# A change to a kernel

A Trainium2 kernel in raw Bass. Each change is traced through the code before it is run; then its result is given, and at the end why.

## The inputs

The reference program's inputs, by name, type and shape:

~~~text
x: float32 [8, 100, 128]
ctx_1024: float32 [8, 1444, 128]
L0_xattn_enc_in_w: float32 [384, 128]
L0_xattn_enc_in_b: float32 [384]
L0_xattn_enc_out_w: float32 [128, 128]
L0_xattn_enc_out_b: float32 [128]
L0_xattn_enc_ff1_w: float32 [512, 128]
L0_xattn_enc_ff1_b: float32 [512]
L0_xattn_enc_ff2_w: float32 [128, 512]
L0_xattn_enc_ff2_b: float32 [128]
L0_xattn_enc_n1_s: float32 [128]
L0_xattn_enc_n1_b: float32 [128]
L0_xattn_enc_n2_s: float32 [128]
L0_xattn_enc_n2_b: float32 [128]
L0_xattn_enc_rel: float32 [256, 16]
L0_xattn_dec_sa_in_w: float32 [384, 128]
L0_xattn_dec_sa_in_b: float32 [384]
L0_xattn_dec_sa_out_w: float32 [128, 128]
L0_xattn_dec_sa_out_b: float32 [128]
L0_xattn_dec_ca_in_w: float32 [384, 128]
L0_xattn_dec_ca_in_b: float32 [384]
L0_xattn_dec_ca_out_w: float32 [128, 128]
L0_xattn_dec_ca_out_b: float32 [128]
L0_xattn_dec_ff1_w: float32 [512, 128]
L0_xattn_dec_ff1_b: float32 [512]
L0_xattn_dec_ff2_w: float32 [128, 512]
L0_xattn_dec_ff2_b: float32 [128]
L0_xattn_dec_n1_s: float32 [128]
L0_xattn_dec_n1_b: float32 [128]
L0_xattn_dec_n2_s: float32 [128]
L0_xattn_dec_n2_b: float32 [128]
L0_xattn_dec_n3_s: float32 [128]
L0_xattn_dec_n3_b: float32 [128]
L0_xattn_dec_rel_self: float32 [256, 16]
L0_xattn_dec_rel_cross: float32 [256, 16]
L1_xattn_in_proj_w: float32 [384, 128]
L1_xattn_in_proj_b: float32 [384]
L1_xattn_out_w: float32 [128, 128]
L1_xattn_out_b: float32 [128]
L1_xattn_score_w: float32 [1, 128]
L1_xattn_score_b: float32 [1]
~~~

## The kernel

This version passes the check below. Parts that the changes do not touch are left out, as marked.

~~~python
import concourse.bass as bass
from concourse import mybir
from contextlib import ExitStack
B, T, Q, D, H, HD = 8, 1444, 100, 128, 16, 8
TOPK = 10
KT, NT = 121, 12
LAST = T - KT * (NT - 1)
CH, NC = 4 * KT, 3
CW = [CH, CH, T - 2 * CH]
QC, NQ = T // 4, 4
MD = 128
HALO = MD - 2
NPROD = 9 * HD
NSTEP = 3 * NT
ROWS = NPROD + NSTEP + 3
SUB = 32
BW = SUB + 2 * HALO
# ... lines 18 to 37 left out
GLEN = SW + KT - 1
RLEN = BW + SUB
G0 = STRIP0 + KT - 1
DTS = dict(fp32=mybir.dt.float32, bf16=mybir.dt.bfloat16, fp32r=mybir.dt.float32r)
class Mem:
    pass
def hinted_loop(nc, eng, start, end):
    return nc.Fori(start, end, engines=[eng.engine], hint_back_edge=True)
def setup_phase(nc, m):
    fp32, bf16 = DTS["fp32"], DTS["bf16"]
    ALU, ACT = mybir.AluOpType, mybir.ActivationFunctionType
    ctx = ExitStack()
    with ctx:
        sb = lambda name, shape, dt: ctx.enter_context(nc.sbuf_tensor(name, shape, dt))
        sem = lambda name: nc.alloc_semaphore(name)
        band = sb("band", [128, H, BW], fp32)
        rest = sb("rest", [128, H, BW], fp32)
        piece = [sb(f"band_piece{s}", [128, H, BW], bf16) for s in range(3)]
        left = sb("left", [128, H], fp32)
# ... lines 57 to 138 left out
    ctx = ExitStack()
    with ctx:
        sb = lambda name, shape, dt: ctx.enter_context(nc.sbuf_tensor(name, shape, dt))
        x = sb("x", [128, NC, CH], fp32)
        xc = sb("xc", [128, NC, CH], fp32)
        sq = sb("sq", [128, NC, CH], fp32)
        sd = sb("sd", [128, NC, CH], fp32)
# ... lines 146 to 216 left out
            def load(b):
                for c in range(NC):
                    n, w = b * NC + c, CW[c]
                    pool.wait_ge(centred, slot_free(n))
                    pool.dma_start(x[:, c, 0:w], m.inputs["ctx"][b, :, CH * c:CH * c + w]).then_inc(x_in[c], 16)
# ... lines 222 to 329 left out
SLOTS = 4
# ... lines 331 to 344 left out
def wait_alone(eng, signal, value, passed):
    eng.wait_ge(signal, value)
    eng.sem_inc(passed, 1)
def rows_of(t):
    return KT if t < NT - 1 else LAST
def strips_of(rows):
    return [(SUB * i, min(SUB, rows - SUB * i)) for i in range(4)]
def attention_phase(nc, m):
    fp32, bf16 = DTS["fp32"], DTS["bf16"]
    ALU, ACT, AX = mybir.AluOpType, mybir.ActivationFunctionType, mybir.AxisListType
    ctx = ExitStack()
    with ctx:
        sb = lambda name, shape, dt: ctx.enter_context(nc.sbuf_tensor(name, shape, dt))
        sem = lambda name: nc.alloc_semaphore(name)
        queries = [sb(f"queries{j}", [ROWS, KT * NT], bf16) for j in range(SLOTS)]
        keys = [sb(f"keys{j}", [ROWS, T], bf16) for j in range(SLOTS)]
# ... lines 361 to 363 left out
        ident3 = sb("ident3", [3 * SUB, SUB], bf16)
# ... lines 365 to 368 left out
        shift = sb("shift", [KT, NT], fp32)
        shift_rest = sb("shift_rest", [KT, NT], fp32)
        pieces = sb("pieces", [128, 3, 32], bf16)
# ... lines 372 to 377 left out
        loaded = [sem(f"a_loaded{j}") for j in range(SLOTS)]
# ... lines 379 to 383 left out
        scored = sem("a_scored")
        maxed = sem("a_maxed")
        lowered = sem("a_lowered")
        split_step = sem("a_split_step")
# ... lines 388 to 391 left out
        exp_out = sem("a_exp_out")
        multiplied = sem("a_multiplied")
        unit_done = sem("a_unit_done")
        copied = sem("a_copied")
        passed = {e: sem(f"a_passed_{e}") for e in ("pool", "sp", "dve")}
# ... lines 397 to 421 left out
            def load(u, h, b, j):
                wait_alone(pool, unit_done, u + 1, passed["pool"])
                first = h * HD
                for s in range(3):
                    src = m.d_qp[b, s:s + 1, bass.ds(first, HD), :].to_broadcast([3, HD, T])
                    pool.dma_start(queries[j][24 * s:24 * s + 24, 0:T], src).then_inc(loaded[j], 16)
                    pool.dma_start(keys[j][24 * s:24 * s + 24, :], m.d_kp[b, :, bass.ds(first, HD), :]).then_inc(loaded[j], 16)
                pool.dma_start(keys[j][NPROD:NPROD + NSTEP, :], m.d_step[bass.ds(h, 1), :, :].rearrange("o r t -> (o r) t")).then_inc(loaded[j], 16)
                pool.dma_start(band[j][:, :, :], m.d_band[bass.ds(h, 1), :, :, :].rearrange("o r i w -> (o r) i w")).then_inc(loaded[j], 16)
                pool.dma_start(v_in[j][:, :], m.d_v[b, bass.ds(h, 1), :, :].rearrange("o p x -> (o p) x")).then_inc(loaded[j], 16)
# ... lines 432 to 517 left out
            def maximum(u, j, i, ns):
                for n in ns:
                    t, half = n // NH, n % NH
                    rows = rows_of(t)
                    x0 = HALF * half - KT * t + STRIP0
                    wait_alone(dve, scored, u * NA + n + 1, passed["dve"])
                    block_ps = a_ps[0:rows, 2 * half:2 * half + 2, 0:KC]
                    nc.vector.tensor_tensor_reduce(
                        out=block_ps, in0=block_ps, in1=strip[i][0:rows, x0:x0 + HALF].rearrange("p (c x) -> p c x", c=2), scale=1.0, scalar=-3e38,
                        op0=ALU.add, op1=ALU.max, accum_out=tops[j % 2][0:rows, t, half:half + 1]).then_inc(maxed, 1)
# ... lines 528 to 631 left out
        def _(act):
# ... lines 633 to 636 left out
            def exponentiate(u, ts):
                for t in ts:
                    rows = rows_of(t)
# ... lines 640 to 648 left out
            def unit(u, i):
# ... lines 650 to 658 left out
def context_phase(nc, m):
    fp32, bf16 = DTS["fp32"], DTS["bf16"]
    ALU, ACT = mybir.AluOpType, mybir.ActivationFunctionType
    ctx = ExitStack()
    with ctx:
        sb = lambda name, shape, dt: ctx.enter_context(nc.sbuf_tensor(name, shape, dt))
        sem = lambda name: nc.alloc_semaphore(name)
        den = sb("den", [B * H, T], fp32)
        x, att, inv, x1, xc, sq, sd, xn, kc, kl = (sb(f"c_{n}", [128, NC, CH], fp32) for n in ("x", "att", "inv", "x1", "xc", "sq", "sd", "xn", "kc", "kl"))
# ... lines 668 to 675 left out
        passed = sem("c_passed")
        loaded, x_loaded, kl_st, kc_st, vl_st, vc_st = ([sem(f"c_{n}{c}") for c in range(NC)] for n in ("loaded", "x_loaded", "kl_st", "kc_st", "vl_st", "vc_st"))
        block = ctx.enter_context(nc.Block())
        @block.sync
        def _(sp):
# ... lines 681 to 686 left out
            with hinted_loop(nc, sp, 0, B) as b:
# ... lines 688 to 692 left out
                for store, ready, src, dst in ((vl_st, vl_out, vl, m.d_vl), (vc_st, vc_out, vc, m.d_vc)):
                    for c in range(NC):
                        n = b * NC + c
                        sp.wait_ge(ready, done(n))
                        part = src[:, c, :, :, :].rearrange("p t g x -> p t (g x)") if src is vc else src[:, c, :, :]
# ... lines 698 to 725 left out
        def _(pe):
            for s in (proj, mean, var, f2_mm, kl_mm, kc_mm, vl_mm, vc_mm):
                pe.sem_inc(s, NC)
            def keys_values(b, chunks, src, k_name, v_name, ready, k_mm, v_mm, k_free, v_free):
                for c in chunks:
# ... lines 731 to 737 left out
                    for t in range(4):
                        rows = min(KT, w - KT * t)
# ... lines 740 to 778 left out
        def _(act):
# ... lines 780 to 782 left out
            def keys_values(b, chunks, k, v, k_name, k_mm, v_mm, k_out, v_out, k_st, v_st):
                for c in chunks:
# ... lines 785 to 790 left out
                    full = w // KT
# ... lines 792 to 818 left out
        def _(dve):
# ... lines 820 to 825 left out
            with hinted_loop(nc, dve, 0, B) as b:
# ... lines 827 to 837 left out
                for c in range(NC):
                    n, w = b * NC + c, CW[c]
                    dve.wait_ge(dev, done(n))
                    nc.vector.reciprocal(sd[:, c, 0:w], sd[:, c, 0:w]).then_inc(recip, 1)
                    dve.wait_ge(recip, done(n))
                    nc.vector.tensor_tensor(xc[:, c, 0:w], xc[:, c, 0:w], sd[:, c, 0:w], ALU.mult).then_inc(scaled, 1)
                for c in range(NC):
                    n, w = b * NC + c, CW[c]
                    dve.wait_ge(f2_mm, done(n))
                    nc.vector.scalar_tensor_tensor(out=x1[:, c, 0:w], in0=f2_ps[:, 0:w], scalar=m.column("e_b2"), in1=x1[:, c, 0:w], op0=ALU.add, op1=ALU.add).then_inc(mem, 1)
NB = 2
# ... lines 849 to 861 stand in the diff
                pe.wait_ge(src_ready, i + 1)
            self.nc.tensor.matmul(mean_ps[i][:, 0:HW], self.m.mean_w[:, :], src[:, i, :], start=True, stop=True).then_inc(self.mean, 1)
        for i in range(NB):
            pe.wait_ge(self.squared, i + 1)
            self.nc.tensor.matmul(var_ps[i][:, 0:HW], self.m.mean_w[:, :], self.sq[:, i, :], start=True, stop=True).then_inc(self.var, 1)
    def vector(self, dve, src, mean_ps):
        ALU = mybir.AluOpType
        for i in range(NB):
            dve.wait_ge(self.mean, i + 1)
            self.nc.vector.tensor_tensor(self.xc[:, i, :], src[:, i, :], mean_ps[i][:, 0:HW], ALU.subtract).then_inc(self.centred, 1)
        for i in range(NB):
            dve.wait_ge(self.dev, i + 1)
            self.nc.vector.reciprocal(self.sd[:, i, :], self.sd[:, i, :]).then_inc(self.recip, 1)
            dve.wait_ge(self.recip, i + 1)
            self.nc.vector.tensor_tensor(self.xc[:, i, :], self.xc[:, i, :], self.sd[:, i, :], ALU.mult).then_inc(self.scaled, 1)
    def gpsimd(self, pool):
        for i in range(NB):
            pool.wait_ge(self.centred, i + 1)
            self.nc.gpsimd.tensor_tensor(self.sq[:, i, :], self.xc[:, i, :], self.xc[:, i, :], mybir.AluOpType.mult).then_inc(self.squared, 1)
    def scalar(self, act, var_ps):
        ACT = mybir.ActivationFunctionType
        for i in range(NB):
            act.wait_ge(self.var, i + 1)
            self.nc.scalar.activation(self.sd[:, i, :], var_ps[i][:, 0:HW], ACT.Sqrt, bias=self.m.eps[:, 0:1]).then_inc(self.dev, 1)
        for i in range(NB):
            act.wait_ge(self.scaled, i + 1)
            self.nc.scalar.activation(self.out[:, i, :], self.xc[:, i, :], ACT.Identity, scale=self.m.column(self.scale), bias=self.m.column(self.shift)).then_inc(self.normed, 1)
def target_self_phase(nc, m):
    fp32 = DTS["fp32"]
    ALU, ACT, AX = mybir.AluOpType, mybir.ActivationFunctionType, mybir.AxisListType
    ctx = ExitStack()
    with ctx:
        sb = lambda name, shape: ctx.enter_context(nc.sbuf_tensor(f"s_{name}", shape, fp32))
        sem = lambda name: nc.alloc_semaphore(f"s_{name}")
# ... lines 896 to 902 stand in the diff
        top, total = sb("top", [Q, H]), sb("total", [Q, H])
# ... lines 904 to 910 stand in the diff
             "inverted", "turned_mm", "turned_out", "averaged", "scaled", "biased_o", "back", "att_out", "proj", "y_out", "cq_mm", "cq_out"))
        passed = {e: sem(f"passed_{e}") for e in ("pool", "dve", "act")}
        block = ctx.enter_context(nc.Block())
        mean_ps, var_ps = [bank[:, i, :] for i in (0, 1)], [bank[:, i, :] for i in (2, 3)]
        def in_pairs(eng, step):
            with hinted_loop(nc, eng, 0, B // 2 - 1) as pair:
# ... lines 917 to 920 left out
        @block.sync
        def _(sp):
            for i in range(NB):
# ... lines 924 to 929 stand in the diff
                pe.sem_inc(s, LEAD)
            pe.sem_inc(turned_mm, 2 * LEAD)
            pe.wait_ge(y_in, 32)
            n1.tensor(pe, m.y, None, mean_ps, var_ps)
            for i in range(NB):
                pe.wait_ge(n1.normed, i + 1)
                nc.tensor.matmul(bank[:, 4 + i, 0:HW], m.weight("s_q"), n1.out[:, i, :], start=True, stop=True).then_inc(q_mm, 1)
# ... lines 937 to 945 left out
            def scores(b, i):
                pe.wait_ge(gathered, b * 3 + 3 + LEAD)
                pe.wait_ge(biased_s, b * 4 + LEAD)
                for h in range(H):
                    last = nc.tensor.matmul(bank[0:Q, h // 4, Q * (h % 4):Q * (h % 4) + Q], qhs[i][:, h, :], kbs[i][:, :], start=True, stop=True)
                    if h % 4 == 3:
                        last.then_inc(scored, 1)
# ... lines 953 to 975 left out
            for i in range(NB):
                pe.wait_ge(n2.normed, i + 1)
                nc.tensor.matmul(bank[:, 6 + i, 0:HW], m.weight("c_q"), n2.out[:, i, :], start=True, stop=True).then_inc(cq_mm, 1)
        @block.gpsimd
        def _(pool):
            for s in (gathered,):
                pool.sem_inc(s, LEAD)
            n1.gpsimd(pool)
# ... lines 984 to 996 stand in the diff
            for s in (expd, turned_out):
                act.sem_inc(s, LEAD)
            n1.scalar(act, var_ps)
            for i in range(NB):
                act.wait_ge(k_mm, i + 1)
                nc.scalar.activation(k[:, 4 * i:4 * i + 4, :].rearrange("p b x -> p (b x)"), bank[:, 6 + i, 0:HW], ACT.Identity, bias=m.column("s_bk")).then_inc(k_out, 1)
# ... lines 1003 to 1016 left out
        def _(dve):
# ... lines 1018 to 1059 left out
            for i in range(NB):
                dve.wait_ge(cq_mm, i + 1)
                nc.vector.tensor_scalar(m.cq[:, 4 * i:4 * i + 4, :].rearrange("p b x -> p (b x)"), bank[:, 6 + i, 0:HW], m.column("c_bq"), SCALE, ALU.add, ALU.mult).then_inc(cq_out, 1)
XSLOTS = 3
PAIR = 2 * HD + 1
GROUPS = 4
GHEADS = H // GROUPS
X0, XC = 482, 481
TURNS = 2 * KT + Q - 1
# ... lines 1069 to 1111 stand in the diff
        def place_turn(v):
            return place(v + 1, 0, GROUPS if v + 1 < B else 0)
        def place_sums(b):
            return place(b + LAG, 0, GROUPS if b + LAG < B else 0) + (1 if b + LAG <= B else 0)
        @block.sync
        def _(sp):
            def load(b):
                if b >= XSLOTS:
                    sp.wait_ge(scored, 2 * NT * (b - XSLOTS + 1))
                sp.dma_start(keys[b % XSLOTS][:, :], m.d_kc[b, :, :]).then_inc(loaded[b % XSLOTS], 16)
            def load_values(b):
# ... lines 1123 to 1138 stand in the diff
            load(2)
            for b in range(XSLOTS, B):
                load(b)
                load_values(b - 1)
            load_values(B - 1)
            sp.wait_ge(sel_in, 16)
        @block.gpsimd
        def _(pool):
            def mask_queries(b):
                if b >= XSLOTS:
# ... lines 1149 to 1170 stand in the diff
            def next_bank(n):
                if n >= BANKS:
                    pe.wait_ge(emptied, n - BANKS + 1)
                return n % BANKS
            def maximum(v, t, groups):
                k, c = t // 3, t % 3
                if t == 0:
                    pe.wait_ge(loaded[v % XSLOTS], 16 * (v // XSLOTS + 1))
                    pe.wait_ge(masked, v + 1)
                lo, w = (0, X0) if c == 0 else (X0 + XC * (c - 1), XC)
                for g in groups:
                    bank = next_bank(place(v, t, g))
# ... lines 1183 to 1193 stand in the diff
                last.then_inc(full, 1)
            def specials(v):
                if v and v <= B:
                    turn(v - 1)
                if v >= LAG:
                    add_up(v - LAG)
            def scores(b, t, half):
                j, n, rows = b % XSLOTS, NT * b + t, rows_of(t)
                groups = range(2 * half, 2 * half + 2)
                if t == 0:
# ... lines 1204 to 1223 stand in the diff
                pe.wait_ge(exp_out, 2 * n + 2)
                if t == 0:
                    pe.wait_ge(v_loaded[b % 2], 16 * (b // 2 + 1))
                    if b:
                        pe.wait_ge(copied, b)
                for r in range(2):
                    for i in range(4):
                        p = 4 * r + i
# ... lines 1232 to 1241 stand in the diff
                ahead = n + AHEAD
# ... lines 1243 to 1264 stand in the diff
                    act.wait_ge(full, place_sums(b - 2) + 1)
                nc.scalar.activation(kept[b % 2][:, :], o_ps[:, 0:4 * Q], ACT.Copy).then_inc(copied, 1)
            for n in range(B * NT):
                rows = rows_of(n % NT)
                if n >= 2:
                    act.wait_ge(multiplied, n - 1)
                for i in range(2):
                    act.wait_ge(scored, 2 * n + i + 1)
                    nc.scalar.activation(probs[n % 2][0:rows, 2 * i:2 * i + 2, :], s_ps[0:rows, 2 * i:2 * i + 2, 0:GHEADS * Q], ACT.Exp).then_inc(exp_out, 1)
                if n % NT == 1 and n > NT:
                    copy_result(n // NT - 1)
            copy_result(B - 1)
        @block.vector
# ... lines 1278 to 1296 stand in the diff
                                                       op0=ALU.add, op1=ALU.max, accum_out=tops[v % 2][:, h, 0:1]).then_inc(emptied, 1)
# ... lines 1298 to 1319 stand in the diff
            def finish(b):
                n = place_sums(b)
                dve.wait_ge(full, n + 1)
                nc.vector.reciprocal(inv[:, :], m_ps[:, n % BANKS, Q:2 * Q]).then_inc(inverted, 1)
                dve.wait_ge(inverted, b + 1)
                nc.vector.tensor_tensor(product[:, :], m_ps[:, n % BANKS, 0:Q], inv[:, :], ALU.mult).then_inc(emptied, 1)
                dve.wait_ge(emptied, n + 1)
                att = m.att[:, :, :].rearrange("p i x -> p (i x)")[:, Q * b:Q * b + Q]
                nc.vector.tensor_scalar(att, product[:, :], m.column("c_bv"), None, ALU.add).then_inc(att_out, 1)
            for v in range(B + LAG):
                if v < B:
                    maximum(v, 0)
                if v and v <= B:
                    turn(v - 1)
                if v >= LAG:
                    finish(v - LAG)
                if v < B:
# ... lines 1337 to 1342 stand in the diff
    ctx = ExitStack()
    with ctx:
        sb = lambda name, shape: ctx.enter_context(nc.sbuf_tensor(f"f_{name}", shape, fp32))
        sem = lambda name: nc.alloc_semaphore(f"f_{name}")
        hid = sb("hid", [128, NB, 4, HW])
# ... lines 1348 to 1352 left out
        before, slots = sb("before", [Q, Q]), sb("slots", [Q, TOPK])
        picked, tq = sb("picked", [128, B * TOPK]), sb("tq", [128, B, TOPK])
        bank = ctx.enter_context(nc.psum_tensor("f_bank", [128, 8, 512], fp32))
# ... lines 1356 to 1455 left out
GR = GH * TOPK
def last_attention_phase(nc, m):
    fp32 = DTS["fp32"]
    ALU, ACT, AX = mybir.AluOpType, mybir.ActivationFunctionType, mybir.AxisListType
    ctx = ExitStack()
    with ctx:
        sb = lambda name, shape: ctx.enter_context(nc.sbuf_tensor(f"l_{name}", shape, fp32))
        sem = lambda name: nc.alloc_semaphore(f"l_{name}")
        keys = [sb(f"keys{i}", [128, T]) for i in range(2)]
# ... lines 1465 to 1467 left out
        top, total = sb("top", [GR, 2]), sb("total", [GR, 2])
# ... lines 1469 to 1473 left out
        s_ps = ctx.enter_context(nc.psum_tensor("l_s_ps", [128, NQ, 512], fp32))
# ... lines 1475 to 1477 left out
        (const_in, gathered, scored, topped, expd, turned_mm, turned_out, averaged, inverted, masked, folded, joined_s, proj, rows_s, placed, out_s, out_st) = (sem(n) for n in (
            "const_in", "gathered", "scored", "topped", "expd", "turned_mm", "turned_out", "averaged", "inverted", "masked", "folded", "joined_s", "proj", "rows_s", "placed", "out_s", "out_st"))
        loaded = [sem(f"loaded{i}") for i in range(2)]
        passed = {e: sem(f"passed_{e}") for e in ("pool", "sp", "act", "dve")}
        block = ctx.enter_context(nc.Block())
        def steps(pair, last=False):
# ... lines 1484 to 1510 left out
        def _(pe):
# ... lines 1512 to 1514 left out
            def scores(b, i, g):
                n = b * 2 + g
                if g == 0:
                    pe.wait_ge(loaded[i], (b - i) * 16 + 32)
                    pe.wait_ge(gathered, b + 1 + LEAD)
                pe.wait_ge(expd, n + LEAD)
                for c in range(NQ):
                    last = nc.tensor.matmul(s_ps[0:GR, c, 0:QC], qh[i][:, GH * g:GH * g + GH, :].rearrange("p h r -> p (h r)"), keys[i][:, QC * c:QC * c + QC], start=True, stop=True)
                last.then_inc(scored, 1)
            def turn(n):
                pe.wait_ge(expd, n + 1 + LEAD)
                pe.wait_ge(turned_out, n + LEAD)
                for t in range(NT):
                    rows = rows_of(t)
                    last = nc.tensor.transpose(t_ps[0:rows, t // 6, GR * (t % 6):GR * (t % 6) + GR], probs[:, :, :].rearrange("p c x -> p (c x)")[:, KT * t:KT * t + rows], m.ident[0:GR, 0:GR])
                last.then_inc(turned_mm, 1)
            def average(i, n):
                pe.wait_ge(turned_out, n + 1 + LEAD)
                pe.wait_ge(masked, n + LEAD)
                for t in range(NT):
                    rows = rows_of(t)
# ... lines 1536 to 1585 left out
        def _(dve):
# ... lines 1587 to 1589 left out
            def maximum(b, i, g):
                dve.wait_ge(scored, b * 2 + g + 1 + LEAD)
                nc.vector.tensor_reduce(top[:, g:g + 1], s_ps[0:GR, :, 0:QC], AX.XY, ALU.max, negate=True).then_inc(topped, 1)
            def batches(pair, last=False):
                for b, i, g, ahead in steps(pair, last):
# ... lines 1595 to 1603 left out
                    if g:
# ... lines 1605 to 1607 left out
                        nc.vector.tensor_tensor(rows_out[:, bass.ds(b, 1), :].rearrange("p o x -> p (o x)"), j_ps[0:TOPK, 128:128 + D], m.row("t_bo")[0:TOPK, :], ALU.add).then_inc(rows_s, 1)
            maximum(0, 0, 0)
            with hinted_loop(nc, dve, 0, B // 2 - 1) as pair:
                batches(pair)
            batches(B // 2 - 1, last=True)
            for b in range(B):
# ... lines 1614 to 1620 stand in the diff
    m.inputs = inputs
    m.out = out
    def dram(name, shape, dt):
        return nc.dram_tensor(name, shape, dt, kind="Internal").ap()
    m.d_qp = dram("d_qp", (B, 3, D, T), bf16)
    m.d_kp = dram("d_kp", (B, 3, D, T), bf16)
# ... lines 1627 to 1633 left out
    m.d_kl, m.d_kc = (dram(n, (B, D, T), fp32) for n in ("d_kl", "d_kc"))
# ... lines 1635 to 1637 left out
    ctx = ExitStack()
    with ctx:
        sb = lambda name, shape, dt: ctx.enter_context(nc.sbuf_tensor(name, shape, dt))
# ... lines 1641 to 1643 left out
        m.ident = sb("ident", [128, 128], fp32)
# ... lines 1645 to 1647 left out
        m.left = sb("left_bias", [128, H], fp32)
        m.right = sb("right_bias", [128, H], fp32)
        m.head_mask = sb("head_mask", [128, H], fp32)
        m.score_b = sb("score_b", [1, 1], fp32)
        m.y = sb("y", [128, NB, HW], fp32)
        m.att = sb("att", [128, NB, HW], fp32)
# ... lines 1654 to 1664 left out
def lay_out(x):
# ... lines 1666 to 1675 left out
    two = lambda n: [g(n)[0:D], g(n)[D:2 * D]]
# ... lines 1677 to 1685 left out
    at = lambda p: np.where(p < 0, np.minimum(-p, MD - 1), np.minimum(p, MD - 1) + MD)
    rev = HALO + SUB - 1 - np.arange(RLEN)
    keys, part = np.arange(T), np.arange(128)
# ... lines 1689 to 1697 left out
    own = part[None, None, :] // HD == (8 * np.arange(2)[None, :, None] + group_row[:, None, None] // TOPK)
    cross_sel = np.zeros((128, 2, 4, 128), np.float32)
    for p in range(H // 2):
        for h in range(2):
            for d in range(HD):
                cross_sel[32 * (p % 4) + HD * h + d, 0, 2 * (p // 4) + h, HD * (2 * p + h) + d] = 1
# ... lines 1704 to 1710 stand in the diff
        "w": np.concatenate(w, 1), "vec": np.stack(vec, 1), "rowv": np.stack(rowv),
        "line": np.tile(g(e + "enc_rel")[at(pos)].T, (1, KT)), "rev": np.tile(g(e + "enc_rel")[at(rev)].T, (1, SUB)),
        "edge": np.stack([g(e + "enc_rel")[MD - 1], g(e + "enc_rel")[2 * MD - 1]]),
        "tile_ind": ind.astype(bf16), "q_steps": q_steps.astype(bf16),
        "ones3": np.ones((3, T), bf16), "ident3": np.tile(np.eye(SUB), (3, 1)).astype(bf16),
        "ident": np.eye(128, dtype=np.float32), "mean": np.full((128, 128), 1 / D, np.float32),
        "den_sel": (part[:, None] == part[None, :] // 32 * 32 + HD).astype(np.float32),
        "self_line": line("dec_rel_self", 2 * Q), "cross_line": line("dec_rel_cross", X0 + Q),
        "cross_turn": np.tile(g(e + "dec_rel_cross")[at(2 * KT - 1 - np.arange(TURNS))].T, (1, KT)),
# ... lines 1720 to 1724 left out
        "slots": np.tile(np.arange(TOPK, dtype=np.float32), (Q, 1)),
# ... lines 1726 to 1738 left out
~~~

## The check

Each version is built for the chip and then run in the instruction-level simulator with its race detector on. The run must end, and the outputs must be finite and agree with the reference within bounds. A version can fail by a data race, a semaphore race, a deadlock, NaN or inf, wrong values, a read of memory that it has not written, or a refusal by the build. The simulator fills memory that was never written with NaN and refuses most reads of bytes that still belong to an earlier tile.

## Change 1, to the kernel above

~~~diff
--- before.py
+++ after.py
@@ -849,13 +849,13 @@
 HW = B * Q // NB
 LEAD = 2
 class Norm:
-    def __init__(self, nc, ctx, m, tag, scale, shift):
+    def __init__(self, nc, ctx, m, tag, scale, shift, like=None):
         sem = lambda n: nc.alloc_semaphore(f"{tag}_{n}")
         self.nc, self.m, self.scale, self.shift = nc, m, scale, shift
         self.mean, self.centred, self.squared, self.var, self.dev, self.recip, self.scaled, self.normed = (
             sem(n) for n in ("mean", "centred", "squared", "var", "dev", "recip", "scaled", "normed"))
         sb = lambda n: ctx.enter_context(nc.sbuf_tensor(f"{tag}_{n}", [128, NB, HW], mybir.dt.float32))
-        self.xc, self.sq, self.sd, self.out = sb("xc"), sb("sq"), sb("sd"), sb("out")
+        self.xc, self.sq, self.sd, self.out = (like.xc, like.sq, like.sd, like.out) if like else (sb("xc"), sb("sq"), sb("sd"), sb("out"))
     def tensor(self, pe, src, src_ready, mean_ps, var_ps):
         for i in range(NB):
             if src_ready is not None:
@@ -896,7 +896,10 @@
         q, k = sb("q", [128, B, Q]), sb("k", [128, B, Q])
         v = sb("v", [Q, B, D])
         bias, mask = sb("bias", [Q, H, Q]), sb("mask", [Q, Q])
-        att = sb("att", [128, NB, HW])
+        att = m.att
+        raw = sb("raw", [KT, H * Q])
+        pieces = [ctx.enter_context(nc.sbuf_tensor(f"s_piece{p}", [KT, H * Q], DTS["bf16"])) for p in range(PIECES)]
+        x = m.cross
         qhs, kbs, vbs, probss = ([sb(f"{n}{i}", shape) for i in range(2)] for n, shape in (
             ("qh", [128, H, Q]), ("kb", [128, Q]), ("vb", [Q, D]), ("probs", [Q, H, Q])))
         turned = sb("turned", [Q, H, Q])
@@ -904,7 +907,7 @@
         out, biased = sb("o", [Q, D]), sb("biased", [Q, D])
         bank = ctx.enter_context(nc.psum_tensor("s_bank", [128, 8, 512], fp32))
         n1 = Norm(nc, ctx, m, "n1", "d_n1s", "d_n1b")
-        n2 = Norm(nc, ctx, m, "n2", "d_n2s", "d_n2b")
+        n2 = Norm(nc, ctx, m, "n2", "d_n2s", "d_n2b", like=n1)
         (y_in, const_in, masked, q_mm, k_mm, v_mm, q_out, k_out, v_out, gathered, scored, biased_s, topped, shifted, expd, summed,
          inverted, turned_mm, turned_out, averaged, scaled, biased_o, back, att_out, proj, y_out, cq_mm, cq_out) = (sem(n) for n in (
              "y_in", "const_in", "masked", "q_mm", "k_mm", "v_mm", "q_out", "k_out", "v_out", "gathered", "scored", "biased_s", "topped", "shifted", "expd", "summed",
@@ -924,6 +927,33 @@
                 sp.dma_start(m.y[:, i, :], m.inputs["tgt"][:, HW * i:HW * i + HW]).then_inc(y_in, 16)
             sp.dma_start(bias[:, :, :], bass.AP(m.inputs["self_line"].tensor, Q - 1, [[2 * Q - 1, Q], [Q * 2 * Q, H], [1, Q]])).then_inc(const_in, 16)
             sp.dma_start(mask[:, :], m.inputs["causal"]).then_inc(const_in, 16)
+            sp.dma_start(x.edge[:, :], m.inputs["cross_edge"].to_broadcast([128, H])).then_inc(x.const_in, 16)
+            sp.dma_start(x.masks[:, :, :], m.inputs["cross_masks"].rearrange("p (k h) -> p k h", k=2)).then_inc(x.const_in, 16)
+            sp.dma_start(x.ident3[:, :], m.inputs["ident3"]).then_inc(x.const_in, 16)
+            def load_bias(k):
+                src = bass.AP(m.inputs["cross_line"].tensor, k * Q * (X0 + Q) + Q - 1, [[X0 + Q - 1, Q], [GHEADS * Q * (X0 + Q), GROUPS], [1, X0]])
+                sp.dma_start(x.bias[:, k:H:GHEADS, :], src).then_inc(x.bias_in[k], 16)
+            def load_raw(t):
+                if t:
+                    sp.wait_ge(x.cut, PIECES * t)
+                src = bass.AP(m.inputs["cross_turn"].tensor, (1 - t) * KT + KT - 1, [[TURNS - 1, KT], [KT * TURNS, H], [1, Q]])
+                sp.dma_start(raw[:, :].rearrange("p (h x) -> p h x", h=H), src).then_inc(x.turn_in, 16)
+            def place_pieces(t):
+                for p in range(PIECES):
+                    if p == 0 and t == 0:
+                        sp.wait_ge(x.cleared, 1)
+                    sp.wait_ge(x.cut, PIECES * t + p + 1)
+                    for i, (a, w) in enumerate(strips_of(KT)):
+                        sp.dma_start(x.near[SUB * p:SUB * p + w, t, i, :], pieces[p][a:a + w, :]).then_inc(x.near_in, 16)
+            load_bias(0)
+            load_raw(0)
+            load_bias(1)
+            sp.dma_start(x.keys[:, :], m.d_kc[0, :, :]).then_inc(x.loaded, 16)
+            place_pieces(0)
+            load_raw(1)
+            load_bias(2)
+            load_bias(3)
+            place_pieces(1)
         @block.tensor
         def _(pe):
             for s in (scored, averaged, back):
@@ -984,13 +1014,53 @@
             pool.wait_ge(q_out, 2)
             pool.wait_ge(k_out, 2)
             pool.wait_ge(v_out, 2)
-            with hinted_loop(nc, pool, 0, B // 2) as pair:
-                for i in range(2):
-                    b = pair * 2 + i
-                    wait_alone(pool, averaged, b - 1 + LEAD, passed["pool"])
-                    nc.gpsimd.tensor_tensor(qhs[i][:, :, :], q[:, bass.ds(b, 1), :].to_broadcast([128, H, Q]), m.head_mask[:, :].unsqueeze(2).to_broadcast([128, H, Q]), ALU.mult).then_inc(gathered, 1)
-                    nc.gpsimd.tensor_copy(kbs[i][:, :], k[:, bass.ds(b, 1), :].rearrange("p o x -> p (o x)")).then_inc(gathered, 1)
-                    nc.gpsimd.tensor_copy(vbs[i][:, :], v[:, bass.ds(b, 1), :].rearrange("p o x -> p (o x)")).then_inc(gathered, 1)
+            def gather(b):
+                i = b % 2
+                pool.wait_ge(averaged, b - 1 + LEAD)
+                nc.gpsimd.tensor_tensor(qhs[i][:, :, :], q[:, b:b + 1, :].to_broadcast([128, H, Q]), m.head_mask[:, :].unsqueeze(2).to_broadcast([128, H, Q]), ALU.mult).then_inc(gathered, 1)
+                nc.gpsimd.tensor_copy(kbs[i][:, :], k[:, b, :]).then_inc(gathered, 1)
+                nc.gpsimd.tensor_copy(vbs[i][:, :], v[:, b, :]).then_inc(gathered, 1)
+            def lower_bias(k):
+                pool.wait_ge(x.const_in, 48)
+                pool.wait_ge(x.bias_in[k], 16)
+                part = x.bias[:, k:H:GHEADS, :]
+                nc.gpsimd.tensor_tensor(part, part, x.edge[0:Q, k:H:GHEADS].unsqueeze(2).to_broadcast([Q, GROUPS, X0]), ALU.subtract).then_inc(x.biased, 1)
+            def lower_raw(t):
+                pool.wait_ge(x.const_in, 48)
+                pool.wait_ge(x.turn_in, 16 * t + 16)
+                near = raw[:, :].rearrange("p (h x) -> p h x", h=H)
+                nc.gpsimd.tensor_tensor(near, near, x.edge[0:KT, :].unsqueeze(2).to_broadcast([KT, H, Q]), ALU.subtract).then_inc(x.split, 1)
+            def cut_first(t):
+                if t:
+                    pool.wait_ge(x.near_in, 16 * 4 * PIECES * t)
+                pool.wait_ge(x.split, 2 * t + 1)
+                nc.gpsimd.tensor_copy(pieces[0][:, :], raw[:, :]).then_inc(x.cut, 1)
+                pool.wait_ge(x.cut, PIECES * t + 1)
+                nc.gpsimd.tensor_tensor(raw[:, :], raw[:, :], pieces[0][:, :], ALU.subtract).then_inc(x.split, 1)
+            def cut_rest(t):
+                pool.wait_ge(x.split, 2 * t + 2)
+                nc.gpsimd.tensor_copy(pieces[1][:, :], raw[:, :]).then_inc(x.cut, 1)
+                pool.wait_ge(x.cut, PIECES * t + 2)
+                nc.gpsimd.tensor_tensor(pieces[2][:, :], raw[:, :], pieces[1][:, :], ALU.subtract).then_inc(x.cut, 1)
+            nc.gpsimd.memset(x.near[:, :, 3, :], 0.0).then_inc(x.cleared, 1)
+            gather(0)
+            gather(1)
+            lower_bias(0)
+            lower_raw(0)
+            gather(2)
+            cut_first(0)
+            gather(3)
+            cut_rest(0)
+            gather(4)
+            lower_bias(1)
+            lower_raw(1)
+            gather(5)
+            cut_first(1)
+            gather(6)
+            cut_rest(1)
+            gather(7)
+            lower_bias(2)
+            lower_bias(3)
             n2.gpsimd(pool)
         @block.scalar
         def _(act):
@@ -1069,43 +1139,53 @@
 AHEAD = NT + 2
 LAG = 3
 BANKS = 3
+ORDER = (2, 3, 0, 1)
+PIECES = 3
+class CrossInputs:
+    def __init__(self, nc, ctx):
+        fp32, bf16 = DTS["fp32"], DTS["bf16"]
+        sb = lambda name, shape, dt=fp32: ctx.enter_context(nc.sbuf_tensor(f"x_{name}", shape, dt))
+        sem = lambda name: nc.alloc_semaphore(f"x_{name}")
+        self.edge, self.masks, self.ident3 = sb("edge", [128, H]), sb("masks", [128, 2, GHEADS]), sb("ident3", [PIECES * SUB, SUB], bf16)
+        self.bias = sb("bias", [Q, H, X0])
+        self.near = sb("near", [PIECES * SUB, 2, 4, H * Q], bf16)
+        self.keys = sb("keys0", [128, T])
+        self.const_in, self.biased, self.turn_in, self.cleared, self.split, self.cut, self.near_in, self.loaded = (
+            sem(n) for n in ("const_in", "biased", "turn_in", "cleared", "split", "cut", "near_in", "loaded0"))
+        self.bias_in = [sem(f"bias_in{k}") for k in range(GHEADS)]
 def target_cross_phase(nc, m):
-    fp32, fp32r = DTS["fp32"], DTS["fp32r"]
+    fp32, bf16 = DTS["fp32"], DTS["bf16"]
     ALU, ACT, AX = mybir.AluOpType, mybir.ActivationFunctionType, mybir.AxisListType
     ctx = ExitStack()
     with ctx:
         sb = lambda name, shape: ctx.enter_context(nc.sbuf_tensor(f"x_{name}", shape, fp32))
         sem = lambda name: nc.alloc_semaphore(f"x_{name}")
-        keys = [sb(f"keys{j}", [128, T]) for j in range(XSLOTS)]
+        x = m.cross
+        keys = [x.keys] + [sb(f"keys{j}", [128, T]) for j in range(1, XSLOTS)]
         qs = [sb(f"qs{j}", [128, GHEADS, Q]) for j in range(XSLOTS)]
         vals = [sb(f"vals{j}", [KT, NT, H // 2 * PAIR]) for j in range(2)]
         probs = [sb(f"probs{j}", [KT, GROUPS, GHEADS * Q]) for j in range(2)]
-        bias = sb("bias", [Q, H, X0])
-        bias_t = sb("bias_t", [KT, 2, H, Q])
-        bias_h, bias_l = sb("bias_h", [KT, 2, H, Q]), sb("bias_l", [KT, 2, H, Q])
-        edge = sb("edge", [128, H])
-        masks = sb("masks", [128, 2, GHEADS])
+        sb16 = lambda name, shape: ctx.enter_context(nc.sbuf_tensor(f"x_{name}", shape, bf16))
+        bias, masks = x.bias, x.masks
         sel = sb("sel", [128, 2, 4, 128])
-        unit, ones = sb("unit", [128, 128]), sb("ones", [128, KT])
+        unit, ones = sb16("unit", [128, 128]), sb16("ones", [128, KT])
         tops = [sb(f"tops{i}", [Q, H, 3]) for i in range(2)]
         top = sb("top", [Q, H])
-        pieces = sb("pieces", [Q, 128])
-        shift = [sb(f"shift{i}", [128, GHEADS, Q]) for i in range(2)]
+        rest = sb("rest", [Q, H])
+        pieces = sb16("pieces", [Q, 128])
+        shift = [sb16(f"shift{i}", [128, GHEADS, Q]) for i in range(2)]
         kept = [sb(f"kept{i}", [128, 4 * Q]) for i in range(2)]
         inv, product = sb("inv", [128, Q]), sb("product", [128, Q])
         s_ps = ctx.enter_context(nc.psum_tensor("x_s_ps", [128, GROUPS, 512], fp32))
         m_ps = ctx.enter_context(nc.psum_tensor("x_m_ps", [128, BANKS, 512], fp32))
         o_ps = ctx.enter_context(nc.psum_tensor("x_o_ps", [128, 512], fp32))
-        (const_in, sel_in, turn_in, turn_low, turn_high, turn_ready, biased, dve_biased, filled, masked, full, emptied, topped, split_step, shifted,
-         scored, exp_out, multiplied, copied, inverted, scaled, att_out) = (sem(n) for n in (
-             "const_in", "sel_in", "turn_in", "turn_low", "turn_high", "turn_ready", "biased", "dve_biased", "filled", "masked", "full", "emptied", "topped", "split_step", "shifted",
-             "scored", "exp_out", "multiplied", "copied", "inverted", "scaled", "att_out"))
-        bias_in = [sem(f"bias_in{k}") for k in range(GHEADS)]
-        loaded = [sem(f"loaded{j}") for j in range(XSLOTS)]
+        (sel_in, filled, masked, full, emptied, topped, split_step, shifted, scored, exp_out, multiplied, copied, inverted, scaled, att_out) = (sem(n) for n in (
+             "sel_in", "filled", "masked", "full", "emptied", "topped", "split_step", "shifted", "scored", "exp_out", "multiplied", "copied", "inverted", "scaled", "att_out"))
+        loaded = [x.loaded] + [sem(f"loaded{j}") for j in range(1, XSLOTS)]
         v_loaded = [sem(f"v_loaded{j}") for j in range(2)]
         block = ctx.enter_context(nc.Block())
         def place(v, t, g):
-            before = GROUPS * (NT * min(v, B) + (t if v < B else 0)) + g
+            before = GROUPS * (NT * min(v, B) + (t if v < B else 0)) + (ORDER.index(g) if g < GROUPS else g)
             turns = max(0, min(v + (t >= 1), B + 1) - 1)
             sums = max(0, v + (t >= 1) - LAG)
             return before + turns + sums
@@ -1123,16 +1203,7 @@
                 if b >= 2:
                     sp.wait_ge(multiplied, NT * (b - 1))
                 sp.dma_start(vals[b % 2][:, :, :], m.d_vc[b, :, :, :]).then_inc(v_loaded[b % 2], 16)
-            sp.dma_start(edge[:, :], m.inputs["cross_edge"].to_broadcast([128, H])).then_inc(const_in, 16)
-            sp.dma_start(masks[:, :, :], m.inputs["cross_masks"].rearrange("p (k h) -> p k h", k=2)).then_inc(const_in, 16)
-            load(0)
-            for k in range(GHEADS):
-                src = bass.AP(m.inputs["cross_line"].tensor, k * Q * (X0 + Q) + Q - 1, [[X0 + Q - 1, Q], [GHEADS * Q * (X0 + Q), GROUPS], [1, X0]])
-                sp.dma_start(bias[:, k:H:GHEADS, :], src).then_inc(bias_in[k], 16)
             load(1)
-            for t in range(2):
-                src = bass.AP(m.inputs["cross_turn"].tensor, (1 - t) * KT + KT - 1, [[TURNS - 1, KT], [KT * TURNS, H], [1, Q]])
-                sp.dma_start(bias_t[:, t, :, :], src).then_inc(turn_in, 16)
             load_values(0)
             sp.dma_start(sel[:, :, :, :], m.inputs["cross_sel"].rearrange("p (k e c) -> p k e c", k=2, e=4)).then_inc(sel_in, 16)
             load_values(1)
@@ -1149,22 +1220,7 @@
                     pool.wait_ge(scored, 2 * NT * (b - XSLOTS + 1))
                 nc.gpsimd.tensor_tensor(qs[b % XSLOTS][:, :, :], m.cq[:, b, :].unsqueeze(1).to_broadcast([128, GHEADS, Q]),
                                         masks[:, 0, :].unsqueeze(2).to_broadcast([128, GHEADS, Q]), ALU.mult).then_inc(masked, 1)
-            pool.wait_ge(const_in, 32)
-            mask_queries(0)
-            for k in range(1, GHEADS):
-                pool.wait_ge(bias_in[k], 16)
-                for g in range(GROUPS):
-                    h = GHEADS * g + k
-                    nc.gpsimd.tensor_tensor(bias[:, h, :], bias[:, h, :], edge[0:Q, h:h + 1].to_broadcast([Q, X0]), ALU.subtract).then_inc(biased, 1)
-                if k == 1:
-                    mask_queries(1)
-            pool.wait_ge(turn_in, 32)
-            for t in range(2):
-                nc.gpsimd.tensor_tensor(bias_t[:, t, :, :], bias_t[:, t, :, :], edge[0:KT, :].unsqueeze(2).to_broadcast([KT, H, Q]), ALU.subtract).then_inc(turn_low, 1)
-            for t in range(2):
-                pool.wait_ge(turn_high, t + 1)
-                nc.gpsimd.tensor_tensor(bias_l[:, t, :, :].bitcast(fp32r), bias_t[:, t, :, :], bias_h[:, t, :, :], ALU.subtract).then_inc(turn_ready, 1)
-            for b in range(2, B):
+            for b in range(B):
                 mask_queries(b)
         @block.tensor
         def _(pe):
@@ -1183,11 +1239,13 @@
                     nc.tensor.matmul(m_ps[0:Q, bank, 0:w], qs[v % XSLOTS][32 * g:32 * g + 32, k, :], keys[v % XSLOTS][32 * g:32 * g + 32, lo:lo + w], start=True, stop=True).then_inc(full, 1)
             def turn(v):
                 bank = next_bank(place_turn(v))
-                pe.wait_ge(split_step, 2 * v + 2)
-                nc.tensor.transpose(m_ps[:, bank, 0:Q], pieces[:, :], m.ident[0:Q, 0:Q]).then_inc(full, 1)
+                pe.wait_ge(split_step, 4 * v + 4)
+                nc.tensor.matmul(m_ps[:, bank, 0:Q], pieces[:, :], unit[0:Q, 0:Q], start=True, stop=True).then_inc(full, 1)
             def add_up(b):
                 bank = next_bank(place_sums(b))
                 pe.wait_ge(copied, b + 1)
+                if b == 0:
+                    pe.wait_ge(sel_in, 16)
                 for k in range(2):
                     for e in range(4):
                         last = nc.tensor.matmul(m_ps[:, bank, Q * k:Q * k + Q], sel[:, k, e, :], kept[b % 2][:, Q * e:Q * e + Q], start=(e == 0), stop=(e == 3), skip_group_check=True)
@@ -1204,20 +1262,19 @@
                     pe.wait_ge(shifted, b + 1)
                 if n:
                     pe.wait_ge(exp_out, 2 * n - 1 + half)
+                if n == 0:
+                    pe.wait_ge(x.near_in, 16 * 4 * PIECES * 2)
                 if t < 2:
-                    if b == 0:
-                        pe.wait_ge(turn_ready, t + 1)
-                    for piece in (bias_h, bias_l):
-                        for g in groups:
-                            nc.tensor.matmul(s_ps[0:rows, g, 0:GHEADS * Q], unit[0:KT, 0:rows].bitcast(fp32r),
-                                             piece[:, t, GHEADS * g:GHEADS * g + GHEADS, :].rearrange("p h x -> p (h x)").bitcast(fp32r),
-                                             start=piece is bias_h, stop=False, skip_group_check=True)
+                    for g in groups:
+                        for i, (p, w) in enumerate(strips_of(rows)):
+                            nc.tensor.matmul(s_ps[p:p + w, g, 0:GHEADS * Q], x.ident3[:, 0:w], x.near[:, t, i, GHEADS * Q * g:GHEADS * Q * g + GHEADS * Q],
+                                             start=True, stop=False, skip_group_check=True)
                 for g in groups:
                     nc.tensor.matmul(s_ps[0:rows, g, 0:GHEADS * Q], keys[j][32 * g:32 * g + 32, KT * t:KT * t + rows],
                                      qs[j][32 * g:32 * g + 32, :, :].rearrange("p h x -> p (h x)"), start=t >= 2, stop=False, skip_group_check=True)
                 for g in groups:
-                    last = nc.tensor.matmul(s_ps[0:rows, g, 0:GHEADS * Q], ones[32 * g:32 * g + 8, 0:rows].bitcast(fp32r),
-                                            shift[b % 2][32 * g:32 * g + 8, :, :].rearrange("p h x -> p (h x)").bitcast(fp32r), start=False, stop=True, skip_group_check=True)
+                    last = nc.tensor.matmul(s_ps[0:rows, g, 0:GHEADS * Q], ones[32 * g:32 * g + PIECES * GHEADS, 0:rows],
+                                            shift[b % 2][32 * g:32 * g + PIECES * GHEADS, :, :].rearrange("p h x -> p (h x)"), start=False, stop=True, skip_group_check=True)
                 last.then_inc(scored, 1)
             def multiply(b, t):
                 n, rows = NT * b + t, rows_of(t)
@@ -1232,10 +1289,9 @@
                         last = nc.tensor.matmul(o_ps[32 * i:32 * i + PAIR, 2 * Q * r:2 * Q * r + 2 * Q], vals[b % 2][0:rows, t, PAIR * p:PAIR * p + PAIR],
                                                 probs[n % 2][0:rows, p // 2, 2 * Q * (p % 2):2 * Q * (p % 2) + 2 * Q], start=(t == 0 and r == 0), stop=(t == NT - 1), skip_group_check=True)
                 last.then_inc(multiplied, 1)
-            pe.wait_ge(sel_in, 16)
-            pe.wait_ge(filled, 3)
+            pe.wait_ge(filled, 4)
             for n in range(AHEAD):
-                maximum(n // NT, n % NT, range(GROUPS))
+                maximum(n // NT, n % NT, ORDER)
                 if n == NT:
                     specials(1)
             for n in range(B * NT):
@@ -1243,22 +1299,19 @@
                 v, t = ahead // NT, ahead % NT
                 scores(n // NT, n % NT, 0)
                 if v < B:
-                    maximum(v, t, range(2))
-                scores(n // NT, n % NT, 1)
+                    maximum(v, t, ORDER[0:2])
                 if n:
                     multiply((n - 1) // NT, (n - 1) % NT)
+                scores(n // NT, n % NT, 1)
                 if v < B:
-                    maximum(v, t, range(2, GROUPS))
+                    maximum(v, t, ORDER[2:4])
                 if t == 0:
                     specials(v)
             multiply(B - 1, NT - 1)
             add_up(B - 1)
         @block.scalar
         def _(act):
-            nc.scalar.activation(unit[:, :].bitcast(fp32r), m.ident[:, :], ACT.Copy).then_inc(filled, 1)
-            for t in range(2):
-                act.wait_ge(turn_low, t + 1)
-                nc.scalar.activation(bias_h[:, t, :, :].bitcast(fp32r), bias_t[:, t, :, :], ACT.Copy).then_inc(turn_high, 1)
+            nc.scalar.activation(unit[:, :], m.ident[:, :], ACT.Copy).then_inc(filled, 1)
             def copy_result(b):
                 act.wait_ge(multiplied, NT * b + NT)
                 if b >= 2:
@@ -1278,19 +1331,14 @@
         def _(dve):
             nc.vector.memset(ones[:, :], 1.0).then_inc(filled, 1)
             nc.vector.memset(o_ps[:, 0:4 * Q], 0.0).then_inc(filled, 1)
-            nc.vector.memset(pieces[:, :], 0.0)
-            dve.wait_ge(const_in, 32)
-            dve.wait_ge(bias_in[0], 16)
-            for g in range(GROUPS):
-                h = GHEADS * g
-                nc.vector.tensor_scalar(bias[:, h, :], bias[:, h, :], edge[0:Q, h:h + 1], None, ALU.subtract).then_inc(dve_biased, 1)
-            dve.wait_ge(dve_biased, GROUPS)
+            nc.vector.memset(pieces[:, :], 0.0).then_inc(filled, 1)
+            dve.wait_ge(filled, 4)
             def maximum(v, t):
                 k, c = t // 3, t % 3
-                for g in range(GROUPS):
+                for g in ORDER:
                     h, n = GHEADS * g + k, place(v, t, g)
-                    if v == 0 and c == 0 and k:
-                        dve.wait_ge(biased, GROUPS * (k - 1) + g + 1)
+                    if v == 0 and c == 0:
+                        dve.wait_ge(x.biased, k + 1)
                     dve.wait_ge(full, n + 1)
                     if c == 0:
                         nc.vector.tensor_tensor_reduce(out=m_ps[0:Q, n % BANKS, 0:X0], in0=m_ps[0:Q, n % BANKS, 0:X0], in1=bias[:, h, :], scale=1.0, scalar=-3e38,
@@ -1298,22 +1346,26 @@
                     else:
                         nc.vector.tensor_reduce(tops[v % 2][:, h, c:c + 1], m_ps[0:Q, n % BANKS, 0:XC], AX.X, ALU.max).then_inc(emptied, 1)
             def lower(v):
-                dve.wait_ge(emptied, place(v, NT - 1, GROUPS - 1) + 1)
+                dve.wait_ge(emptied, place(v, NT - 1, ORDER[-1]) + 1)
                 nc.vector.tensor_reduce(top[:, :], tops[v % 2][:, :, :], AX.X, ALU.max, negate=True).then_inc(topped, 1)
                 dve.wait_ge(topped, v + 1)
                 if v:
                     dve.wait_ge(full, place_turn(v - 1) + 1)
-                at = lambda s: pieces[:, :].rearrange("p (g r) -> p g r", g=GROUPS)[:, :, s:2 * GHEADS:2]
-                high = top[:, :].rearrange("p (g h) -> p g h", g=GROUPS)
-                nc.vector.tensor_copy(at(0).bitcast(fp32r), high).then_inc(split_step, 1)
-                dve.wait_ge(split_step, 2 * v + 1)
-                nc.vector.tensor_tensor(at(1), high, at(0), ALU.subtract).then_inc(split_step, 1)
+                at = lambda s: pieces[:, :].rearrange("p (g r) -> p g r", g=GROUPS)[:, :, s:PIECES * GHEADS:PIECES]
+                high, left = (z[:, :].rearrange("p (g h) -> p g h", g=GROUPS) for z in (top, rest))
+                nc.vector.tensor_copy(at(0), high).then_inc(split_step, 1)
+                dve.wait_ge(split_step, 4 * v + 1)
+                nc.vector.tensor_tensor(left, high, at(0), ALU.subtract).then_inc(split_step, 1)
+                dve.wait_ge(split_step, 4 * v + 2)
+                nc.vector.tensor_copy(at(1), left).then_inc(split_step, 1)
+                dve.wait_ge(split_step, 4 * v + 3)
+                nc.vector.tensor_tensor(at(2), left, at(1), ALU.subtract).then_inc(split_step, 1)
             def turn(v):
                 n = place_turn(v)
                 dve.wait_ge(full, n + 1)
                 if v >= 2:
                     dve.wait_ge(scored, 2 * NT * (v - 1))
-                nc.vector.tensor_tensor(shift[v % 2][:, :, :].bitcast(fp32r), m_ps[:, n % BANKS, 0:Q].unsqueeze(1).to_broadcast([128, GHEADS, Q]),
+                nc.vector.tensor_tensor(shift[v % 2][:, :, :], m_ps[:, n % BANKS, 0:Q].unsqueeze(1).to_broadcast([128, GHEADS, Q]),
                                         masks[:, 1, :].unsqueeze(2).to_broadcast([128, GHEADS, Q]), ALU.mult).then_inc(shifted, 1)
                 dve.wait_ge(shifted, v + 1)
                 dve.sem_inc(emptied, 1)
@@ -1337,6 +1389,12 @@
                     for t in range(1, NT):
                         maximum(v, t)
                     lower(v)
+def target_attention_phases(nc, m):
+    ctx = ExitStack()
+    with ctx:
+        m.cross = CrossInputs(nc, ctx)
+        target_self_phase(nc, m)
+        target_cross_phase(nc, m)
 def target_forward_phase(nc, m):
     fp32 = DTS["fp32"]
     ALU, ACT, AX = mybir.AluOpType, mybir.ActivationFunctionType, mybir.AxisListType
@@ -1614,7 +1672,7 @@
                 dve.wait_ge(placed, b // 4 * 4 + 4)
                 nc.vector.scalar_tensor_tensor(out=final[:, b, :], in0=m.tok[:, b, :], scalar=m.kept[:, b:b + 1], in1=s_ps[0:Q, b // 4, D * (b % 4):D * (b % 4) + D], op0=ALU.mult, op1=ALU.add).then_inc(out_s, 1)
 PHASES = [setup_phase, norm_and_project_phase, attention_phase, context_phase,
-          target_self_phase, target_cross_phase, target_forward_phase, last_attention_phase]
+          target_attention_phases, target_forward_phase, last_attention_phase]
 def build(nc, inputs, out):
     fp32, bf16 = DTS["fp32"], DTS["bf16"]
     m = Mem()
@@ -1704,7 +1762,7 @@
                 cross_sel[32 * (p % 4) + 2 * HD, 1, 2 * (p // 4) + h, HD * (2 * p + h) + d] = 1
     cross_masks = np.zeros((128, 2, GHEADS), np.float32)
     cross_masks[:, 0] = part[:, None] % 32 // HD == np.arange(GHEADS)[None, :]
-    cross_masks[:, 1] = part[:, None] % 32 // 2 == np.arange(GHEADS)[None, :]
+    cross_masks[:, 1] = part[:, None] % 32 // PIECES == np.arange(GHEADS)[None, :]
     bf16 = mybir.dt.np(mybir.dt.bfloat16)
     return {
         "ctx": g("ctx_1024").transpose(0, 2, 1), "tgt": g("x").transpose(2, 0, 1).reshape(D, B * Q),
~~~

### Trace

1. The diff in order.
 - `Norm` gains `like`; n2 shares n1's `xc, sq, sd, out`.
 - Self phase: `att = m.att`; new `raw`, three bf16 `pieces`; `x = m.cross`.
 - Self SP: loads of edge, masks, ident3, four bias parts, raw twice, `x.keys`; 24 DMAs into `x.near`.
 - Self Pool: loop unrolled to `gather(b)`; new `lower_bias`, `lower_raw`, `cut_first`, `cut_rest`, memset of `x.near[:, :, 3, :]`.
 - `ORDER = (2, 3, 0, 1)`, `PIECES = 3`, `CrossInputs`.
 - Cross phase: buffers shared or made bf16, `rest` added, semaphores moved.
 - `place` numbers groups by `ORDER.index(g)`.
 - Cross SP/Pool: loads and lowering removed.
 - PE: `turn` is a matmul waiting for `4 * v + 4`; `sel_in` waited in `add_up(0)`; near matmuls by strip; 12-row shift matmul; `multiply` moved between the halves.
 - ACT: `bias_h` removed. DVE: fills, ORDER, four split steps.
 - Phase list, `cross_masks` divided by PIECES.

2. Shared norm buffers. Does n2 overwrite data of n1 still being read? `n1.out` feeds the q, k and v projections, and Pool waits `q_out`, `k_out`, `v_out` at 2 before any gather. The n2 work follows attention, projection and the residual, all derived from those. The chain orders it, as far as the printed lines show; the DVE lines in the middle are left out.

3. Self-phase piece pipeline. For t=0: `lower_raw` waits `turn_in` 16, split becomes 1; `cut_first` writes pieces[0] (cut 1), subtracts (split 2); `cut_rest` gives cut 2 and 3. SP `place_pieces(0)` waits cleared 1 and cut 1, 2, 3, and issues 12 DMAs: near_in 192. `load_raw(1)` waits cut 3, by which time Pool's last read of raw has completed. For t=1, `cut_first` waits `16 * 4 * PIECES * 1` = 192, exactly all DMAs of t=0, and SP cannot issue any of t=1 until cut 4. No early fill of the count. The final value 384 is what PE waits for in `scores` at n=0.

4. Unwritten bytes of near? strips_of(121) = (0,32), (32,32), (64,32), (96,25). Strip 3 leaves rows 25..31 of each piece unwritten by DMA; the memset covers index 3 on all 96 partitions, and `cleared` orders it before the DMAs.

5. Gather order. `gather(b)` waits averaged b+1, with LEAD 2 pre-added; gather(7) waits 8. PE's `scores` waits gathered 3b+5, fed by three increments per gather plus 2. Cutting work between gathers depends only on SP loads and near DMAs, so no cycle arises here.

6. Space. The shared set is bias 30848 + near 25600 + keys 5776 B plus small ones, about 62 KB; cross loses three 12800 B bias tensors and gains 25600 B. The cross phase shrinks.

7. bf16 split. `at(s)` covers s, s+3, s+6, s+9, four columns; the mask `part % 32 // 3 == h` matches rows 0..11. `pieces.T @ unit` gives [128, Q] in fp32. PE waits 4v+4; DVE waits 4v+1, 4v+2, 4v+3 between dependent steps. `top` is rewritten only after 4v+3 has been met, and `rest` after full of the turn, which itself needed 4v+4. Fill: ACT 1 plus DVE 3 equals the 4 waited for.

8. Near matmuls. Each strip writes partitions p..p+w of bank g with start=True. The Trainium skill's PSUM page says start clears a bank only on the quadrants written, so four strips at 0, 32, 64, 96 do not clear one another. The 121-row matmul then accumulates on written partitions. bf16 operands on both sides: legal.

9. Moved multiply. `multiply(n-1)` waits exp_out 2n; `scores(n, 1)` also waits 2n. ACT at n needs multiplied n-1, which came a round earlier. No new cycle.

10. Numbering of m_ps uses. Does `place` still count fulls in issue order? For v<8 PE issues groups 2,3,0,1 and index gives 0,1,2,3: agrees. `place_turn(v)` for v+1<8 passes GROUPS=4, kept as 4. v=0: 48+4+0+0 = 52; real fulls before turn(0): 48 + 4 = 52. Agrees. Middle v=4: place(5,0,4) = 244 + 4 turns + 2 sums = 250; real: 244 + 4 + 2. Agrees.

11. Last trip, v=7: `place(v + 1, 0, GROUPS if v + 1 < B else 0)` passes g=0. There 0 meant "no maximum before it", but `ORDER.index(g) if g < GROUPS` turns 0 into 2. So place(8,0,0) = 4*(12*8+0) + 2 + turns (min(8,9)-1 = 7) + sums (8-3 = 5) = 398. The real number of fulls issued before turn(7) is 384 + 7 + 5 = 396.

12. Is that harmless? PE at n=82 (ahead 96, v=8, t=0) runs specials(8): turn(7), `next_bank(398)` waits emptied 396, which DVE reaches once all 396 earlier uses are drained. The matmul raises full from 396 to 397. Next add_up(5): place_sums(5) = 398 + 1 = 399, `next_bank(399)` waits emptied 397.
 DVE at v=8 runs `turn(7)`: `dve.wait_ge(full, n + 1)` is 399. Full stands at 397 and can rise only by PE's add_up(5), which waits for emptied 397, which only this DVE turn supplies by `dve.sem_inc(emptied, 1)`. Each waits for the other.

13. Could anything else raise them? No maximum exists for v>=8, full is incremented only by maximum, turn and add_up on PE, and emptied by DVE in maximum, turn and finish, all in queue behind the blocked wait. Even without PE's block, full would be 398, still below 399. No printed line closes it.

14. Weighing. The self-phase handoff and bf16 split hold on the printed lines. The off-by-two at B-1 is certain on every schedule, since it comes from fixed counts. The expected outcome is a hang late in the cross phase: DVE on full 399, PE on emptied 397.

Verdict before the run: it deadlocks (chance of passing: 4 in 100).

### Result

The version failed with a data race.

~~~text
RaceCondition: Single-core race (core 0)
WRITE(x_vals1) without proper synchronization with prior op READ(s_piece0) that updates x_near_in to 208, but this WRITE only waited on x_near_in >= 192 since its last clear or decrement (4678 increments before that are not counted). Both are SDMA packets (numbered per (queue, engine) ring, over the whole run, in the order their producers registered them): prior is packets on HWDGE queue of SP (qSPDynamicHW) engines 0,1,2,3,4,5,6,7,8,9,10,11,12,13,14,15 (#1643 on engine 0); current is packets on HWDGE queue of SP (qSPDynamicHW) engines 0,1,2,3,4,5,6,7,8,9,10 (#1658 on engine 0): the two DMAs s [cut]
Prior Instruction I-12855 :  SP DMACopy wait:S[x_cut]>=4 out=[dt.bfloat16@x_near_set+6400:[[12800, 32], [1, 1600]]] in=[dt.bfloat16@s_piece0_set:[[1600, 32], [1, 1600]]] queue=qSPDynamicHW mode=Copy oob_is_err=True cce_op=AluOpType.bypass single_packet=False ant_dge_precooked=False  update:S[x_near_in]+=16
Current Instruction I-13618 :  SP DMACopy out=[dt.float32@x_vals1_set:[[1632, 121], [1, 1632]]] in=[dt.float32@d_vc_set+197472:[[1632, 121], [1, 1632]]] queue=qSPDynamicHW mode=Copy oob_is_err=True cce_op=AluOpType.bypass single_packet=False ant_dge_precooked=True  update:S[x_v_loaded1]+=16
~~~

## Trying a fix

The cross phase's load of `vals[1]` overwrites memory of `pieces[0]`, which a self-phase DMA may still read. `place_pieces(0)` raises `x.near_in` to 12 * 16 = 192; the named read is the first of `place_pieces(1)`, raising it to 208. The change added these reads, but only PE waits for 384, later. SP must wait before the self phase frees its buffers; its end is the earliest common point. Two hangs lie behind this. As steps 11 and 12 found, `place` counts two too many for v >= B. Also, PE at n = 13 now runs `multiply(1, 0)`, waiting for `copied` 1, before `scores(1, 1, 1)`, while ACT copies only after `scored` 28 from those scores. The copy can precede both exponentials.

~~~diff
--- before.py
+++ after.py
@@ -955,4 +955,5 @@
             load_bias(3)
             place_pieces(1)
+            sp.wait_ge(x.near_in, 16 * 4 * PIECES * 2)
         @block.tensor
         def _(pe):
@@ -1186,5 +1187,5 @@
         block = ctx.enter_context(nc.Block())
         def place(v, t, g):
-            before = GROUPS * (NT * min(v, B) + (t if v < B else 0)) + (ORDER.index(g) if g < GROUPS else g)
+            before = GROUPS * (NT * min(v, B) + (t if v < B else 0)) + (ORDER.index(g) if v < B and g < GROUPS else g)
             turns = max(0, min(v + (t >= 1), B + 1) - 1)
             sums = max(0, v + (t >= 1) - LAG)
@@ -1322,9 +1323,9 @@
                 if n >= 2:
                     act.wait_ge(multiplied, n - 1)
+                if n % NT == 1 and n > NT:
+                    copy_result(n // NT - 1)
                 for i in range(2):
                     act.wait_ge(scored, 2 * n + i + 1)
                     nc.scalar.activation(probs[n % 2][0:rows, 2 * i:2 * i + 2, :], s_ps[0:rows, 2 * i:2 * i + 2, 0:GHEADS * Q], ACT.Exp).then_inc(exp_out, 1)
-                if n % NT == 1 and n > NT:
-                    copy_result(n // NT - 1)
             copy_result(B - 1)
         @block.vector
~~~

All 24 piece DMAs give 384, so SP's wait covers every read of the pieces and adds no cycle. `place_turn(7)` becomes 396, `place_sums(5)` 397 and `place_sums(6)` 398, as issued. At n = 13 the copy needs `multiplied` 12, already met, and frees PE. No space is added. The left-out self-phase lines and the shared norm buffers could still hide a race, and the outputs were never compared; success is likelier than not. Chance of passing: 80 in 100.

The patched version passed the check.

The pass bears out the wait for 384. It shows that no hang is left in the simulated run, but neither hang was met in a run or mended alone, and the patched version was not run on a chip. The patch cures the fault. It keeps the moved `multiply` and gives up the overlap of the last piece DMAs with the cross phase's first loads. Both exponentials at `n % NT == 1` now follow the copy, whose wait for `multiplied` is no stricter than the one that ACT has already passed. The end of SP's self phase is one place for the wait, not the only one: it could also stand in the cross phase, if it came before every write to the freed bytes. Moving `multiply` back would also remove the second hang.

## Why change 1 failed

The deciding rule is in the Trainium skill's DMA page: the ordering available is the completion semaphore, and nothing orders DMAs across the 16 engines. The two DMAs are spread over their engines differently (0 to 15 against 0 to 10 in the report), so their place on one SP queue does not protect the later write. A chip could therefore put value data into `x.near`; how often was not run. Before the change the self phase had no `pieces`, and its printed SP DMAs only loaded.

For the second hang, a wait is safe only if its increment does not depend on work queued behind it. Before the change `scores(n, 1)` stood ahead of `multiply`, so ACT could reach the copy.

The trace in hindsight. No step asked who still reads `s_piece0` when its context closes. Step 3 stopped at "The final value 384 is what PE waits for", which orders the readers of `x.near` and does not cover the lifetime of the source `pieces`. Step 6 added sizes only. The printed `ctx.enter_context` for `pieces`, SP's last line `place_pieces(1)` and the unguarded `load_values(1)` showed the gap.

Step 9's "No new cycle" is false: it compared the `exp_out` waits and left out the wait for `copied` under `if t == 0`. That hang was not run by itself; the patched version removes it by moving `copy_result` ahead of ACT's exponentials.

Steps 11 to 13 recount correctly (398 against 396), also not run by themselves; the patched version removes this with `v < B` in `place`. Step 14's "The self-phase handoff and bf16 split hold on the printed lines" is false for the handoff, which is where the race lies. It also overlooked that n=13 would block PE before n=82, and that the race lies earlier still.

To carry over. When a change adds DMAs whose source buffer is freed at a phase's end, look for a wait on their full count before the freed bytes are reused. When a call moves ahead of another on one engine, re-run the first trip on which its conditional wait (here `copied`) becomes active.
